# A change to a kernel

A Trainium2 kernel in raw Bass. Each change is traced through the code before it is run; then its result is given, and at the end why.

## The inputs

From the reference program:

~~~python
kernel_name = 'mk_recurrent_d2_jaxref_r8_50f9f7'
~~~

The reference program's inputs, by name, type and shape:

~~~text
L0_attn_x: float32 [8, 256, 256]
L0_attn_W_qkv: float32 [256, 768]
L0_attn_W_o: float32 [256, 256]
L0_ffn_W1: float32 [1024, 256]
L0_ffn_W2: float32 [256, 1024]
L0_ffn_W3: float32 [1024, 256]
L1_attn_wq: float32 [2048, 256]
L1_attn_wk: float32 [2048, 256]
L1_attn_wv: float32 [2048, 256]
L1_attn_wo: float32 [256, 2048]
L1_attn_q_norm_w: float32 [128]
L1_attn_k_norm_w: float32 [128]
L1_attn_rope_cos: float32 [256, 64]
L1_attn_rope_sin: float32 [256, 64]
L1_ffn_gate_w: float32 [16, 256]
L1_ffn_gate_b: float32 [16]
L1_ffn_w1_shared: float32 [256, 176]
L1_ffn_w2_shared: float32 [176, 256]
L1_ffn_w3_shared: float32 [256, 176]
L1_ffn_w1_routed: float32 [16, 256, 176]
L1_ffn_w2_routed: float32 [16, 176, 256]
L1_ffn_w3_routed: float32 [16, 256, 176]
~~~

## The kernel

This version passes the check below. Parts that the changes do not touch are left out, as marked.

~~~python
import concourse.bass as bass
from concourse import mybir
from contextlib import ExitStack
F32 = mybir.dt.float32
F32R = mybir.dt.float32r
BF16 = mybir.dt.bfloat16
ALU = mybir.AluOpType
ACT = mybir.ActivationFunctionType
AX = mybir.AxisListType
P = 128
NB, T, D = 8, 256, 256
# ... lines 12 to 20 stand in the diff
NU = H1 // 2
CAP = 50.0
NE, TOPK, HE = 16, 4, 176
NR = NE * HE // P
NC = NR + 2
# ... lines 26 to 32 stand in the diff
            return ctx.enter_context(nc.semaphore(name))
        def sb(name, shape, dt=F32, stack=ctx):
            return stack.enter_context(nc.sbuf_tensor(name, shape, dt))
        banks = [ctx.enter_context(nc.psum_tensor(f"bank{i}", [P, 512], F32)) for i in range(2)]
        trio = ctx.enter_context(nc.psum_tensor("trio", [P, 3, 512], F32))
        more = ctx.enter_context(nc.psum_tensor("more", [P, 3, 512], F32))
        xs_all = sb("x_all", [P, NT, D])
        probT = sb("probT", [P, NB * T], F32R)
        ident = sb("ident", [P, P])
        raw = sb("raw", [P, 2, 2048])
        qk_scale = sb("qk_scale", [P, H1])
        tri_mul = sb("tri_mul", [P, P])
        half_pow = sb("half_pow", [P, 8])
# ... lines 46 to 52 stand in the diff
        w2_a = sa("w2_a", [P, NJ * D])
# ... lines 54 to 66 stand in the diff
        pT0 = sa("pT0", [P, 3, GH, P])
        rden0 = sa("rden0", [P, NG, TT, GH])
        y0 = sa("y0", [P, TT, D])
        th0, hid = sa("th0", [P, 2, T]), sa("hid", [P, 2, T])
        hid_h, hid_l = sa("hid_h", [P, 4, T], F32R), sa("hid_l", [P, 4, T], F32R)
        wvo_h, wvo_l = sa("wvo_h", [P, 1280], F32R), sa("wvo_l", [P, 1280], F32R)
        gate_bias, before = sa("gate_bias", [P, NE]), sa("before", [P, NE, NE])
        st1, mv1, ve1, rs1 = sa("st1", [P, TT, 6]), sa("mv1", [P, TT, 2]), sa("ve1", [P, TT]), sa("rs1", [P, TT])
        waited = sa("waited", [P, 1])
# ... lines 76 to 113 left out
        x0_loaded, x_loaded, consts_loaded = sem("x0_loaded"), sem("x_loaded"), sem("consts_loaded")
        ident_loaded, w2_loaded = sem("ident_loaded"), sem("w2_loaded")
        raw_loaded = [sem("raw_loaded0"), sem("raw_loaded1")]
        out_stored = sem("out_stored")
        consts_made, rope_made, pow_made = sem("consts_made"), sem("rope_made"), sem("pow_made")
        wa_hi, wa_lo = sem("wa_hi"), sem("wa_lo")
        fw_step, fw_hi, fw_lo, fw_done, w2_hi, w2_lo = (sem(n) for n in (
            "fw_step", "fw_hi", "fw_lo", "fw_done", "w2_hi", "w2_lo"))
        xT0_ps, qk0_ps, v0_ps, s0_ps, pT0_ps, y0_ps, yT0_ps, o0_ps, up_ps, down_ps = (sem(n) for n in (
            "xT0_ps", "qk0_ps", "v0_ps", "s0_ps", "pT0_ps", "y0_ps", "yT0_ps", "o0_ps", "up_ps", "down_ps"))
        xT1_ps, lgT_ps, lg_ps, probT_ps = (sem(n) for n in ("xT1_ps", "lgT_ps", "lg_ps", "probT_ps"))
        xT0h_sb, v0_sb, exp0, pT0_sb, yT0h_sb, s0_sb, th0_sb, hidh_sb = (sem(n) for n in (
# ... lines 126 to 138 stand in the diff
        qk1_ps, v1_ps, qT1_ps, kT1_ps, s1_ps, y1_ps, yT1_ps, o1_ps = (sem(n) for n in (
            "qk1_ps", "v1_ps", "qT1_ps", "kT1_ps", "s1_ps", "y1_ps", "yT1_ps", "o1_ps"))
        xs_sb, sq_sb, v1_sb, qT1_sb, tanh1, exp1, yT1h_sb, bw_hi = (sem(n) for n in (
            "xs_sb", "sq_sb", "v1_sb", "qT1_sb", "tanh1", "exp1", "yT1h_sb", "bw_hi"))
        ssq_sb, msq_sb, rstd_sb, qn_sb, masked1 = (sem(n) for n in ("ssq_sb", "msq_sb", "rstd_sb", "qn_sb", "masked1"))
        kT1_sb, rden1_sb, y1_sb, yT1l_sb, acc1, bw_lo, v1_ones = (sem(n) for n in (
            "kT1_sb", "rden1_sb", "y1_sb", "yT1l_sb", "acc1", "bw_lo", "v1_ones"))
        up1_ps, gate_ps, prob_ps, down1_ps, gT_ps = (sem(n) for n in ("up1_ps", "gate_ps", "prob_ps", "down1_ps", "gT_ps"))
        h3_sb, u_sb, th1_sb, wu_sb, z1_sb, z1h_sb, z1l_sb, acc_sb = (sem(n) for n in (
# ... lines 148 to 154 stand in the diff
            eng.wait_ge(s, value)
# ... lines 156 to 175 stand in the diff
            sp.dma_start(cosT_sb[:], rope_cosT).then_inc(consts_loaded, 16)
            sp.dma_start(sinT_sb[:], rope_sinT).then_inc(consts_loaded, 16)
            sp.dma_start(xs_all[:, TT:NT // 2, :],
                         x[1:NB // 2].rearrange("b (t p) d -> p (b t) d", p=P)).then_inc(x_loaded, 16)
            sp.wait_ge(wa_hi, 1)
            sp.wait_ge(wa_lo, 1)
            sp.dma_start(raw[:, 0, :], pack_w1).then_inc(raw_loaded[0], 16)
            sp.wait_ge(wa_hi, 2)
            sp.wait_ge(wa_lo, 2)
            sp.dma_start(raw[:, 1, :], pack_w3).then_inc(raw_loaded[1], 16)
# ... lines 186 to 188 left out
            sp.wait_ge(wa_hi, 4)
            sp.wait_ge(wa_lo, 4)
            sp.wait_ge(fw_lo, 1)
            for n in range(2):
                sp.dma_start(raw[:, (A_LOADS + n) % 2, :], pack_attn[n]).then_inc(raw_loaded[(A_LOADS + n) % 2], 16)
            def store_norm(b):
                sp.wait_ge(xT1l_sb, b + 1)
                for s, part in enumerate((xT1h_c, xT1l_c)):
                    sp.dma_start(xT1_dram[s, bass.ds(b, 1)].rearrange("a p n -> p (a n)"),
                                 part[:].bitcast(F32).rearrange("p k t -> p (k t)")).then_inc(xT1_stored, 16)
            def load_norm(b):
                sp.wait_ge(xT1_stored, 32 * (b + 1) if b == NB - 1 else 32 * (NB - 1))
# ... lines 201 to 222 left out
            with sp.Fori(0, C_PAIRS // 2 - 1) as w:
                for n in range(2):
# ... lines 225 to 228 left out
                    sp.dma_start(raw[:, half, 0:1792],
                                 pack_moe[bass.ds(2 * w + n + 2, 1)].rearrange("a p n -> p (a n)"))\
                      .then_inc(raw_loaded[half], 16)
# ... lines 232 to 235 left out
            sp.wait_ge(out_stored, 16 * (NT // 2))
        @block.tensor
        def _(pe):
            def bank(n):
                return banks[n % 2]
            def three(o, wh, wl, mh, ml, first, last):
                pe.matmul(o, wh, mh, start=first, stop=False)
                pe.matmul(o, wl, mh, start=False, stop=False)
                return pe.matmul(o, wh, ml, start=False, stop=last)
# ... lines 245 to 251 left out
            def up(b, j):
                n = UP_BANK[j]
                o = banks[n][:, :].rearrange("p (g t) -> p g t", g=2)
                for g, (wh, wl) in enumerate(((w1_h, w1_l), (w3_h, w3_l))):
                    for k in range(KD):
                        last = three(o[:, g, :], wh[:, k, j * P:(j + 1) * P], wl[:, k, j * P:(j + 1) * P],
# ... lines 258 to 276 stand in the diff
                for i in blocks:
                    n = 3 * g + i
                    after(pe, pT0_sb, 12 * b + n - 1)
                    o = more[:, n % 2, :].rearrange("p (h q) -> p h q", h=GH)
                    for h in range(GH):
# ... lines 282 to 295 left out
            def down(b, j):
                pe.wait_ge(hidl_sb, 8 * b + j + 1)
                o = more[:, 2, :].rearrange("p (t d) -> p t d", t=TT)
                for t in range(TT):
                    c = slice(t * P, (t + 1) * P)
                    pe.matmul(o[:, t, :], hid_h[:, j % 4, c], w2_h[:, j, :], start=(j == 0 and t == 0), stop=False,
                              skip_group_check=True)
                    pe.matmul(o[:, t, :], hid_l[:, j % 4, c], w2_h[:, j, :], start=False, stop=False, skip_group_check=True)
                    last = pe.matmul(o[:, t, :], hid_h[:, j % 4, c], w2_l[:, j, :], start=False, stop=j == NJ - 1,
                                     skip_group_check=True)
# ... lines 306 to 313 left out
            def logits_T(b, n=0):
                pe.wait_ge(xT1l_sb, b + 1)
# ... lines 316 to 337 left out
            def project_out(b):
# ... lines 339 to 341 left out
                for tt in range(TT):
                    for k in range(KD):
                        c = slice(tt * P, (tt + 1) * P)
                        pe.matmul(o[:, tt, :], yT0h[:, k, c], wo[0][:, k, :], start=k == 0, stop=False)
# ... lines 346 to 357 stand in the diff
                o = banks[0][:, :].rearrange("p (t d) -> p t d", t=TT)
                wv = [w[:, 0:512].rearrange("p (k d) -> p k d", k=KD) for w in (wvo_h, wvo_l)]
                for tt in range(TT):
                    for k in range(KD):
                        c = slice(tt * P, (tt + 1) * P)
                        pe.matmul(o[:, tt, :], xT0h[:, k, c], wv[0][:, k, :], start=k == 0, stop=False)
                        pe.matmul(o[:, tt, :], xT0l[:, k, c], wv[0][:, k, :], start=False, stop=False)
                        last = pe.matmul(o[:, tt, :], xT0h[:, k, c], wv[1][:, k, :], start=False, stop=k == KD - 1)
                last.then_inc(v0_ps, 1)
            def batch(b, first, final):
                t = b - 1
                pe.wait_ge(xT0l_sb, b + 1)
                if first:
                    pe.wait_ge(wa_lo, 1)
# ... lines 372 to 393 stand in the diff
                pe.wait_ge(hid_sb, 8 * b + 1)
                up(b, 2)
                scores(b, 1)
                probs_T(b, 0, (0, 1))
                pe.wait_ge(hid_sb, 8 * b + 2)
# ... lines 399 to 401 left out
                pe.wait_ge(hid_sb, 8 * b + 3)
                up(b, 3)
                if first:
                    pe.wait_ge(fw_lo, 1)
                    pe.wait_ge(hid_sb, 4)
# ... lines 407 to 419 left out
                pe.wait_ge(hid_sb, 8 * b + 4)
# ... lines 421 to 673 left out
                        last = pe.transpose(o[:, t, k * P:(k + 1) * P], g_o[:, k, c:c + P], ident[:])
                last.then_inc(gT_ps, 1)
# ... lines 676 to 690 stand in the diff
                    for h in range(GH):
                        c = slice(h * P, (h + 1) * P)
                        if t == 0:
                            o, i = pex[:, 0, h, :], trio[:, 0, c]
                        else:
                            o, i = pex[:, 1:3, h, :], trio[:, 1:3, c]
# ... lines 697 to 705 left out
            def gate_tanh(b, j):
# ... lines 707 to 709 left out
                act.activation(th0[:, j % 2, :], banks[n][:, 0:T], ACT.Tanh, scale=0.5).then_inc(th0_sb, 1)
            def hidden_hi(b, j):
                act.wait_ge(hid_sb, 8 * b + j + 1)
                after(act, down_ps, 8 * b + j - 3)
                act.activation(hid_h[:, j % 4, :], hid[:, j % 2, :], ACT.Copy).then_inc(hidh_sb, 1)
# ... lines 715 to 719 left out
            def norm_T1(b, n=0):
# ... lines 721 to 723 left out
                act.activation(xT1h_c[:].rearrange("p k t -> p (k t)"), banks[n][:, :], ACT.Copy).then_inc(xT1h_sb, 1)
            def logits_T(b, n=0):
                act.wait_ge(lgT_ps, b + 1)
                act.activation(lgT[:], banks[n][:, 0:T], ACT.Copy).then_inc(lgT_sb, 1)
            def logits_tanh(b):
                act.wait_ge(lg_ps, b + 1)
                o = banks[1][:, 0:TT * P].rearrange("p (t e) -> p t e", t=TT)
                act.activation(r_th[:], o[:, :, 0:NE], ACT.Tanh, scale=0.5).then_inc(rth_sb, 1)
            def route_T(b, n=0):
                act.wait_ge(probT_ps, b + 1)
                act.activation(probT[:, bass.ds(b * T, T)], banks[n][:, 0:T], ACT.Copy).then_inc(probT_sb, 1)
            def project_out(b):
                act.wait_ge(o0_ps, b + 1)
                after(act, x1_sb, b)
                act.activation(s0[:].rearrange("p t d -> p (t d)"), banks[0][:, :], ACT.Copy).then_inc(s0_sb, 1)
            def ffn_hi(n, w):
                raw_ready(act, n)
                act.activation(w[:].rearrange("p k c -> p (k c)"), raw[:, n % 2, :], ACT.Copy).then_inc(wa_hi, 1)
            def batch(b, first, final):
# ... lines 743 to 756 stand in the diff
                               ACT.Copy).then_inc(v0_sb, 1)
                if first:
                    ffn_hi(3, w3_h)
                gate_tanh(b, 0)
# ... lines 761 to 766 stand in the diff
                if not first:
                    norm_T1(t)
                probs_T(b, 0, (2,))
                exps(b, 1)
                if first:
# ... lines 772 to 777 stand in the diff
                    for i in range(4):
                        act.wait_ge(fw_done, i + 1)
                        act.activation(w2_h[:, 2 * i:2 * i + 2, :].rearrange("p j d -> p (j d)"), banks[i % 2][:, :],
                                       ACT.Copy, scale=0.5 * float(FF) ** -0.5).then_inc(w2_hi, 1)
# ... lines 782 to 803 left out
                    norm_T0(b + 1)
                hidden_hi(b, 7)
# ... lines 806 to 811 stand in the diff
            with act.Fori(1, NB - 1) as b:
# ... lines 813 to 816 left out
            def unit_hi(v, par, q):
                raw_half = (A_LOADS + par) % 2
                if q == 0:
                    act.wait_ge(raw_loaded[raw_half], (v - par) * 8 + 16 * ((A_LOADS + par) // 2 + 1))
                    after(act, o1_ps, NB * (v - 1))
                c = slice(512 * q, 512 * q + 512)
                act.activation(bw_h[:, par, c], raw[:, raw_half, c], ACT.Copy).then_inc(bw_hi, 1)
            def scores_exp(n, i):
# ... lines 825 to 827 left out
                for h in range(2):
                    act.activation(pT1[:, r, h, 0:T], trio[:, 0, h * T:(h + 1) * T], ACT.Tanh,
                                   scale=rstd[:, r, 2 + h:3 + h])
                    last = act.activation(pT1[:, r, h, T:T + P], trio[:, 1, h * P:(h + 1) * P], ACT.Tanh,
                                          scale=rstd[:, r, 6 + h:7 + h])
                last.then_inc(tanh1, 1)
            def step(n, i, first, last_unit, next_unit):
                def live(lag):
                    return not first or i >= lag
                for tt in range(TT):
# ... lines 838 to 840 left out
                    act.activation(xs[:, i % 2, tt, :, :, :].rearrange("p s h e -> p (s h e)"), banks[tt][:, :],
                                   ACT.Copy).then_inc(xs_sb, 1)
# ... lines 843 to 938 left out
        def _(dve):
# ... lines 940 to 945 left out
            def lo(out, full, hi):
                return dve.tensor_tensor(out=out, in0=full, in1=f32(hi), op=ALU.subtract)
# ... lines 948 to 966 left out
            def normalise(b, xn, mv, rs, rs_sem, xn_sem):
                dve.wait_ge(rs_sem, b + 1)
                for t in range(TT):
                    dve.tensor_scalar(out=xn[:, t, :], in0=tile(b, t), scalar1=mv[:, t, 0:1], scalar2=rs[:, t:t + 1],
                                      op0=ALU.subtract, op1=ALU.mult).then_inc(xn_sem, 1)
            stats(0, st0, mv0, ve0, st0_sb, mv0_sb, ve0_sb)
# ... lines 973 to 988 stand in the diff
                                  axis=AX.X, op=ALU.max, negate=True).then_inc(max0, 1)
                dve.tensor_reduce(out=nmax[:, g, 1, :], in_=trio[:, 1:3, :].rearrange("p c (h k) -> p h c k", h=GH),
                                  axis=AX.XY, op=ALU.max, negate=True).then_inc(max0, 1)
            def hidden(b, j):
# ... lines 993 to 995 left out
                dve.scalar_tensor_tensor(out=th0[:, r, :], in0=th0[:, r, :], scalar=1.0, in1=banks[n][:, 0:T],
                                         op0=ALU.add, op1=ALU.mult).then_inc(z0_sb, 1)
                dve.wait_ge(z0_sb, 8 * b + j + 1)
                after(dve, hidl_sb, 8 * b + j - 1)
                dve.tensor_tensor(out=hid[:, r, :], in0=banks[n][:, T:2 * T], in1=th0[:, r, :], op=ALU.mult)\
                   .then_inc(hid_sb, 1)
            def heads_out(b, g):
# ... lines 1003 to 1005 left out
                dve.reciprocal(out=rden0[:, g, :, :], in_=o[:, :, :, E0]).then_inc(rden0_sb, 1)
# ... lines 1007 to 1016 left out
            def gate_s(b):
                dve.wait_ge(gf_sb, b + 1)
                dve.wait_ge(s0_sb, b + 1)
                dve.tensor_tensor(out=gate0[:], in0=gate0[:], in1=s0[:], op=ALU.mult).then_inc(sgf_sb, 1)
            def residual(b):
                dve.wait_ge(sgf_sb, b + 1)
                dve.scalar_tensor_tensor(out=seq(b), in0=gate0[:], scalar=0.5, in1=seq(b), op0=ALU.mult, op1=ALU.add)\
                   .then_inc(x1_sb, 1)
# ... lines 1025 to 1028 left out
            def router(b):
# ... lines 1030 to 1055 left out
                lo(r_split[:, :, NE:2 * NE], r_p[:], r_split[:, :, 0:NE]).then_inc(split_sb, 1)
            def butterfly(k):
# ... lines 1058 to 1064 left out
                dve.tensor_tensor(out=o[:, :, k % 2, :], in0=i[:, :, 0, :], in1=i[:, :, 1, :],
                                  op=(ALU.add, ALU.subtract)[k % 2]).then_inc(fw_step, 1)
            def hadamard_lo():
# ... lines 1068 to 1070 left out
                for i in range(4):
                    dve.wait_ge(w2_hi, i + 1)
                    c = slice(2 * i, 2 * i + 2)
                    dve.scalar_tensor_tensor(out=w2_l[:, c, :].rearrange("p j d -> p (j d)"), in0=banks[i % 2][:, :],
                                             scalar=0.5 * float(FF) ** -0.5,
                                             in1=f32(w2_h[:, c, :]).rearrange("p j d -> p (j d)"),
                                             op0=ALU.mult, op1=ALU.subtract).then_inc(w2_lo, 1)
            def batch(b, first, final):
# ... lines 1079 to 1081 left out
                        butterfly(k)
                def ffn_lo(n, wl, wh):
# ... lines 1084 to 1110 stand in the diff
                hidden(b, 2)
                beside(3, 4)
                maxima(b, 1)
# ... lines 1114 to 1120 stand in the diff
                hidden(b, 4)
                maxima(b, 2)
# ... lines 1123 to 1138 left out
                lo(yT0l[:].rearrange("p k t -> p (k t)"), banks[0][:, :], yT0h[:].rearrange("p k t -> p (k t)"))\
                    .then_inc(yT0l_sb, 1)
            norm_T0(0)
# ... lines 1142 to 1147 stand in the diff
            dve.tensor_copy(hadamard_r[:], hadamard[:])
            dve.tensor_scalar(out=gate_bias[:], in0=gate_bias[:], scalar1=0.5, scalar2=None, op0=ALU.add)\
# ... lines 1150 to 1156 left out
            def unit_lo(v, par, q):
# ... lines 1158 to 1160 left out
                lo(bw_l[:, par, c], raw[:, half, c], bw_h[:, par, c]).then_inc(bw_lo, 1)
            def squares(n, i, tt):
                dve.wait_ge(xs_sb, 2 * n + tt + 1)
                x_qk = xs[:, i % 2, tt, :, :, :].rearrange("p s h e -> p (s h e)")
                dve.tensor_tensor(out=sq[:, tt, :], in0=x_qk, in1=x_qk, op=ALU.mult).then_inc(sq_sb, 1)
                dve.wait_ge(sq_sb, 2 * n + tt + 1)
                dve.tensor_reduce(out=ssq[:, i % 2, tt, :], in_=sq[:, tt, :].rearrange("p (h e) -> p h e", h=4),
                                  axis=AX.X, op=ALU.add).then_inc(ssq_sb, 1)
            def mean_squares(n, i):
                dve.wait_ge(ssq_sb, 2 * n + 2)
                dve.tensor_scalar(out=msq[:, i % 2, :], in0=ssq[:, i % 2, :, :].rearrange("p t h -> p (t h)"),
                                  scalar1=1.0 / E1, scalar2=RMS_EPS, op0=ALU.mult, op1=ALU.add).then_inc(msq_sb, 1)
            def key_T(n, i, unit):
                dve.wait_ge(kT1_ps, n + 1)
                dve.tensor_tensor(out=kT1[:, i % 2, :, :], in0=more[:, 2, :].rearrange("p (h t) -> p h t", h=2),
                                  in1=qk_scale[:, bass.ds(2 * unit, 2)].unsqueeze(2).to_broadcast([P, 2, T]),
                                  op=ALU.mult).then_inc(kT1_sb, 1)
# ... lines 1178 to 1256 left out
            def four_chunks(w, first, final):
                for i in range(16):
# ... lines 1259 to 1281 left out
                    else:
                        dve.wait_ge(wu_sb, m + 1)
                        dve.wait_ge(th1_sb, m + 1)
                        dve.scalar_tensor_tensor(out=z1[:, r, :], in0=th1[:, r, :], scalar=1.0, in1=w_u[:, r, :],
                                                 op0=ALU.add, op1=ALU.mult).then_inc(z1_sb, 1)
# ... lines 1287 to 1295 left out
            for n in range(NBLK):
                dve.wait_ge(tho_sb, n + 1)
                after(dve, gT_ps, 2 * n)
                dve.scalar_tensor_tensor(out=g_o[:], in0=th_o[:], scalar=1.0, in1=acc[:, :, n * BLK:(n + 1) * BLK],
                                         op0=ALU.add, op1=ALU.mult).then_inc(go_sb, 1)
                for b in (2 * n, 2 * n + 1):
                    dve.wait_ge(gT_ps, b + 1)
                    s = s_acc[:, 2 * b:2 * b + 2, :].rearrange("p t d -> p (t d)")
                    dve.tensor_tensor(out=s, in0=banks[b % 2][:, :], in1=s, op=ALU.mult).then_inc(so_sb, 1)
                    dve.wait_ge(so_sb, b + 1)
                    xb = xs_all[:, 2 * b:2 * b + 2, :].rearrange("p t d -> p (t d)")
                    dve.scalar_tensor_tensor(out=xb, in0=s, scalar=0.25, in1=xb, op0=ALU.mult, op1=ALU.add)\
                       .then_inc(o_sb_made, 1)
# ... lines 1309 to 1315 stand in the diff
                pool.wait_ge(ve_sem, b + 1)
                pool.tensor_tensor(out=rs[:], in0=ve[:], in1=half_pow[:, 0:TT], op=ALU.pow).then_inc(rs_sem, 1)
# ... lines 1318 to 1342 stand in the diff
                    hidden_lo(b, j)
                if not final:
                    inverse_root(b + 1, ve0, rs0, ve0_sb, rs0_sb)
                for j in range(5, NJ):
# ... lines 1347 to 1349 left out
            pool.tensor_tensor(out=cosT_sb[:], in0=cosT_sb[:], in1=cosT_sb[:], op=ALU.mult).then_inc(rope_made, 1)
            pool.tensor_tensor(out=sinT_sb[:], in0=sinT_sb[:], in1=sinT_sb[:], op=ALU.mult).then_inc(rope_made, 1)
            pool.wait_ge(rope_made, 2)
            pool.tensor_tensor(out=cosT_sb[:], in0=cosT_sb[:], in1=sinT_sb[:], op=ALU.add).then_inc(rope_made, 1)
            pool.wait_ge(rope_made, 3)
            pool.tensor_tensor(out=cosT_sb[:], in0=cosT_sb[:], in1=col[0], op=ALU.mult).then_inc(rope_made, 1)
            pool.wait_ge(rope_made, 4)
            pool.tensor_tensor(out=cosT_sb[:], in0=cosT_sb[:], in1=col[1], op=ALU.mult).then_inc(rope_made, 1)
            pool.wait_ge(rope_made, 5)
            pool.tensor_scalar(out=qk_scale[:], in0=cosT_sb[:], scalar1=float(E1) ** -0.5 / CAP, scalar2=0.0,
                               op0=ALU.mult, op1=ALU.add).then_inc(rope_made, 1)
# ... lines 1361 to 1376 left out
            def mask(n, i):
                pool.wait_ge(exp1, n + 1)
                p = pT1[:, i % 2, :, :].rearrange("p h (c t) -> p h c t", c=3)[:, :, ::2, :]
                pool.tensor_tensor(out=p, in0=p, in1=tri_mul[:].unsqueeze(1).unsqueeze(1).to_broadcast([P, 2, 2, P]),
                                   op=ALU.mult).then_inc(masked1, 1)
# ... lines 1382 to 1401 left out
def _layouts(x, W_qkv, W_o, W1, W2, W3, wq, wk, wv, wo, gate_w, w1s, w2s, w3s, w1r, w2r, w3r):
    import numpy as np
# ... lines 1404 to 1414 stand in the diff
    attn = []
    for n in range(NU):
        r = slice(2 * E1 * n, 2 * E1 * (n + 1))
        both = np.concatenate([wq[r].T, wk[r].T], 1)
        attn.append(np.concatenate([chunks(both).reshape(P, -1), chunks(np.ascontiguousarray(wv[r].T)).reshape(P, -1),
                                    chunks(np.ascontiguousarray(wo[:, r].T)).reshape(P, -1)], 1))
# ... lines 1421 to 1429 left out
    expert_rows = np.zeros((P, NC * P), f)
    for e in range(NE):
        expert_rows[[e, NE + e], e * HE:(e + 1) * HE] = 1
    moe = []
    for n in range(NC // 2):
# ... lines 1435 to 1441 stand in the diff
                pack_attn=np.stack(attn), pack_moe=np.stack(moe))
def _rotations(rope_cos, rope_sin):
    import numpy as np
    return {n: np.repeat(np.asarray(v)[:H1].T, 2, axis=0) for n, v in (("rope_cosT", rope_cos), ("rope_sinT", rope_sin))}
def _constants():
    import numpy as np
    f = np.float32
    r = np.arange(P)
    hadamard = np.array([[1.0]])
# ... lines 1451 to 1466 stand in the diff
           L1_ffn_gate_w, L1_ffn_gate_b, L1_ffn_w1_shared, L1_ffn_w2_shared, L1_ffn_w3_shared, L1_ffn_w1_routed,
           L1_ffn_w2_routed, L1_ffn_w3_routed):
    import numpy as np
    import concourse.bacc as bacc
    from concourse.bass_utils import run_bass_kernel_spmd
    a = [np.asarray(v) for v in (L0_attn_x, L0_attn_W_qkv, L0_attn_W_o, L0_ffn_W1, L0_ffn_W2, L0_ffn_W3, L1_attn_wq,
# ... lines 1473 to 1484 left out
~~~

## The check

Each version is built for the chip and then run in the instruction-level simulator with its race detector on. The run must end, and the outputs must be finite and agree with the reference within bounds. A version can fail by a data race, a semaphore race, a deadlock, NaN or inf, wrong values, a read of memory that it has not written, or a refusal by the build. The simulator fills memory that was never written with NaN and refuses most reads of bytes that still belong to an earlier tile.

## Change 1, to the kernel above

~~~diff
--- before.py
+++ after.py
@@ -12,9 +12,10 @@
 TT, KD = T // P, D // P
 NT = NB * TT
 H0, E0 = 16, 16
-HP = 32
-NG = H0 * HP // P
-GH = H0 // NG
+GH = 4
+NG = H0 // GH
+GR = GH * E0
+KR = GR + 2
 FF = 1024
 NJ = FF // P
 H1, E1 = 16, 128
@@ -26,7 +27,7 @@
 NBLK, BLK = 4, 512
 LN_EPS, RMS_EPS = 1e-5, 1e-6
 def build(nc, x, pack_qk, pack_vo, pack_w1, pack_w3, pack_w2, pack_attn, pack_moe, gate_b, q_norm, k_norm,
-          rope_cosT, rope_sinT, ident_c, hadamard_c, tri_add_c, tri_mul_c, alibi_q_c, alibi_k_c, before_c, out):
+          rope_cosT, rope_sinT, ident_c, hadamard_c, tri_add_c, tri_mul_c, alibi_q_c, alibi_k_c, head_mask_c, before_c, out):
     ctx = ExitStack()
     with ctx:
         def sem(name):
@@ -46,7 +47,7 @@
         a_stack = ExitStack()
         def sa(name, shape, dt=F32):
             return sb(name, shape, dt, a_stack)
-        wqk_h, wqk_l = sa("wqk_h", [P, 2, KD, 512], F32R), sa("wqk_l", [P, 2, KD, 512], F32R)
+        wqk_h, wqk_l = sa("wqk_h", [P, KD, NG * P], F32R), sa("wqk_l", [P, KD, NG * P], F32R)
         w1_h, w1_l = sa("w1_h", [P, KD, FF], F32R), sa("w1_l", [P, KD, FF], F32R)
         w3_h, w3_l = sa("w3_h", [P, KD, FF], F32R), sa("w3_l", [P, KD, FF], F32R)
         w2_h, w2_l = sa("w2_h", [P, NJ, D], F32R), sa("w2_l", [P, NJ, D], F32R)
@@ -54,13 +55,14 @@
         hadamard, hadamard_r = sa("hadamard", [P, P]), sa("hadamard_r", [P, P], F32R)
         ident_b, tri_add = sa("ident_b", [P, P], BF16), sa("tri_add", [P, GH, P], BF16)
         tri_add32 = sa("tri_add32", [P, P])
-        alibi_q, alibi_k = sa("alibi_q", [P, NG]), sa("alibi_k", [P, T])
+        head_mask = sa("head_mask", [P, GH])
         cosT_sb, sinT_sb, norm_w = sa("cosT_sb", [P, H1]), sa("sinT_sb", [P, H1]), sa("norm_w", [P, 2])
         st0, mv0, ve0, rs0 = sa("st0", [P, TT, 6]), sa("mv0", [P, TT, 2]), sa("ve0", [P, TT]), sa("rs0", [P, TT])
         xn0 = sa("xn0", [P, TT, D])
         xT0h, xT0l = sa("xT0h", [P, KD, T], F32R), sa("xT0l", [P, KD, T], F32R)
-        qT0, kT0 = sa("qT0", [P, 2, T]), sa("kT0", [P, NG, T])
-        qz0 = sa("qz0", [P, NG, GH, T])
+        qT0h, qT0l = sa("qT0h", [P, NG, T], F32R), sa("qT0l", [P, NG, T], F32R)
+        kT0, kz0 = sa("kT0", [P, 2, T]), sa("kz0", [P, GH, T])
+        kz0h, kz0l = sa("kz0h", [P, 2, GH, T], F32R), sa("kz0l", [P, 2, GH, T], F32R)
         v0 = sa("v0", [P, TT, H0, E0 + 1])
         nmax = sa("nmax", [P, NG, 2, GH])
         pex = sa("pex", [P, 3, GH, P])
@@ -126,13 +128,13 @@
             "xT0h_sb", "v0_sb", "exp0", "pT0_sb", "yT0h_sb", "s0_sb", "th0_sb", "hidh_sb"))
         thf_sb, xT1h_sb, lgT_sb, rth_sb, probT_sb = (sem(n) for n in (
             "thf_sb", "xT1h_sb", "lgT_sb", "rth_sb", "probT_sb"))
-        qT0_sb, qz0_sb, qz0_zero, xT1_stored = (sem(n) for n in (
-            "qT0_sb", "qz0_sb", "qz0_zero", "xT1_stored"))
+        kT0_sb, qT0h_sb, qT0l_sb, kz0_sb, kz0h_sb, kz0l_sb, alibi_hi, alibi_lo, xT1_stored = (sem(n) for n in (
+            "kT0_sb", "qT0h_sb", "qT0l_sb", "kz0_sb", "kz0h_sb", "kz0l_sb", "alibi_hi", "alibi_lo", "xT1_stored"))
         xT1_loaded = [sem(f"xT1_loaded{b}") for b in range(NB)]
         st0_sb, mv0_sb, ve0_sb, rs0_sb, xn0_sb = (sem(n) for n in ("st0_sb", "mv0_sb", "ve0_sb", "rs0_sb", "xn0_sb"))
         st1_sb, mv1_sb, ve1_sb, rs1_sb, xn1_sb = (sem(n) for n in ("st1_sb", "mv1_sb", "ve1_sb", "rs1_sb", "xn1_sb"))
-        xT0l_sb, xT1l_sb, qk0_sb, max0, z0_sb, hid_sb, hidl_sb = (sem(n) for n in (
-            "xT0l_sb", "xT1l_sb", "qk0_sb", "max0", "z0_sb", "hid_sb", "hidl_sb"))
+        xT0l_sb, xT1l_sb, max0, z0_sb, hid_sb, hidl_sb = (sem(n) for n in (
+            "xT0l_sb", "xT1l_sb", "max0", "z0_sb", "hid_sb", "hidl_sb"))
         rden0_sb, y0_sb, yT0l_sb, gf_sb, sgf_sb, x1_sb, route, split_sb = (sem(n) for n in (
             "rden0_sb", "y0_sb", "yT0l_sb", "gf_sb", "sgf_sb", "x1_sb", "route", "split_sb"))
         split_hi = sem("split_hi")
@@ -148,7 +150,7 @@
             "h3_sb", "u_sb", "th1_sb", "wu_sb", "z1_sb", "z1h_sb", "z1l_sb", "acc_sb"))
         cw_hi, cw_lo, rows_made, tho_sb, go_sb, so_sb, o_sb_made = (sem(n) for n in (
             "cw_hi", "cw_lo", "rows_made", "tho_sb", "go_sb", "so_sb", "o_sb_made"))
-        N_CONST = 11
+        N_CONST = 12
         def after(eng, s, value):
             if isinstance(value, int) and value <= 0:
                 return
@@ -156,20 +158,23 @@
         A_LOADS, C_PAIRS = 4, NC // 2
         def raw_ready(eng, n):
             eng.wait_ge(raw_loaded[n % 2], 16 * (n // 2 + 1))
-        QK_BANK = (1, 1, 0, 1)
         UP_BANK = (1, 0, 1, 1, 1, 1, 0, 1)
         MIX_BANK = (0, 0, 1, 1)
+        alibi_q = kz0[GR:KR, :, :].rearrange("p h t -> p (h t)")
+        alibi_k = xs_all[GR:KR, NT // 2:NT, :].rearrange("p t d -> p (t d)")
         block = ctx.enter_context(nc.Block())
         @block.sync
         def _(sp):
             sp.dma_start(xs_all[:, 0:TT, :], x[0].rearrange("(t p) d -> p t d", p=P)).then_inc(x0_loaded, 16)
             sp.dma_start(ident[:], ident_c).then_inc(ident_loaded, 16)
-            sp.dma_start(raw[:, 0, :], pack_qk).then_inc(raw_loaded[0], 16)
+            sp.dma_start(raw[:, 0, 0:KD * NG * P], pack_qk).then_inc(raw_loaded[0], 16)
             sp.dma_start(raw[:, 1, 0:1280], pack_vo).then_inc(raw_loaded[1], 16)
             sp.dma_start(w2_a[:], pack_w2).then_inc(w2_loaded, 16)
-            for dst, src in ((alibi_q, alibi_q_c), (alibi_k, alibi_k_c), (tri_add32, tri_add_c),
+            for dst, src in ((head_mask, head_mask_c), (tri_add32, tri_add_c),
                              (hadamard, hadamard_c), (tri_mul, tri_mul_c), (before, before_c)):
                 sp.dma_start(dst[:], src).then_inc(consts_loaded, 16)
+            sp.dma_start(alibi_q, alibi_q_c).then_inc(consts_loaded, 16)
+            sp.dma_start(alibi_k, alibi_k_c).then_inc(consts_loaded, 16)
             sp.dma_start(gate_bias[:], gate_b.partition_broadcast(P)).then_inc(consts_loaded, 16)
             sp.dma_start(norm_w[:, 0:1], q_norm).then_inc(consts_loaded, 16)
             sp.dma_start(norm_w[:, 1:2], k_norm).then_inc(consts_loaded, 16)
@@ -258,19 +263,19 @@
                                      xT0h[:, k, :], xT0l[:, k, :], k == 0, k == KD - 1)
                 last.then_inc(up_ps, 1)
             def scores(b, g):
-                pe.wait_ge(qz0_sb, 4 * b + g + 1)
-                pe.wait_ge(qk0_sb, 4 * b + g + 1)
+                pe.wait_ge(kz0l_sb, 4 * b + g + 1)
+                pe.wait_ge(qT0l_sb, 2 * b + g // 2 + 1)
                 after(pe, exp0, 4 * b + g)
-                for t in range(TT):
-                    pe.matmul(trio[:, 2 * t, :], ident_b[:], tri_add[:].rearrange("p h k -> p (h k)"),
-                              start=True, stop=False, skip_group_check=True)
-                    for h in range(GH):
-                        last = pe.matmul(trio[:, 2 * t, h * P:(h + 1) * P], qz0[:, g, h, t * P:(t + 1) * P],
-                                         kT0[:, g, t * P:(t + 1) * P], start=False, stop=h == GH - 1,
-                                         skip_group_check=True)
-                for h in range(GH):
-                    last = pe.matmul(trio[:, 1, h * P:(h + 1) * P], qz0[:, g, h, P:T], kT0[:, g, 0:P],
-                                     start=True, stop=True)
+                for i, (qt, kt) in enumerate(((0, 0), (1, 0), (1, 1))):
+                    o, c = trio[:, i, :], slice(qt * P, (qt + 1) * P)
+                    q = [v[0:KR, g, c] for v in (qT0h, qT0l)]
+                    k = [v[0:KR, g % 2, :, kt * P:(kt + 1) * P] for v in (kz0h, kz0l)]
+                    if qt == kt:
+                        pe.matmul(o, ident_b[:], tri_add[:].rearrange("p h k -> p (h k)"), start=True, stop=False)
+                    o = o.rearrange("p (h k) -> p h k", h=GH)
+                    pe.matmul(o, q[0], k[0], start=qt != kt, stop=False)
+                    pe.matmul(o, q[0], k[1], start=False, stop=False)
+                    last = pe.matmul(o, q[1], k[0], start=False, stop=True)
                 last.then_inc(s0_ps, 1)
             def probs_T(b, g, blocks):
                 pe.wait_ge(exp0, 4 * b + g + 1)
@@ -346,12 +351,12 @@
                         pe.matmul(o[:, tt, :], yT0l[:, k, c], wo[0][:, k, :], start=False, stop=False)
                         last = pe.matmul(o[:, tt, :], yT0h[:, k, c], wo[1][:, k, :], start=False, stop=k == KD - 1)
                 last.then_inc(o0_ps, 1)
-            def queries_keys(b, g):
-                o = banks[QK_BANK[g]][:, :].rearrange("p (s t) -> p s t", s=2)
-                for s in range(2):
+            def queries_keys(b, pair):
+                o = banks[1][:, :].rearrange("p (g t) -> p g t", g=2)
+                for n in range(2):
+                    c = slice((2 * pair + n) * P, (2 * pair + n + 1) * P)
                     for k in range(KD):
-                        c = slice(g * P, (g + 1) * P)
-                        last = three(o[:, s, :], wqk_h[:, s, k, c], wqk_l[:, s, k, c], xT0h[:, k, :], xT0l[:, k, :],
+                        last = three(o[:, n, :], wqk_h[:, k, c], wqk_l[:, k, c], xT0h[:, k, :], xT0l[:, k, :],
                                      k == 0, k == KD - 1)
                 last.then_inc(qk0_ps, 1)
             def values(b):
@@ -372,22 +377,19 @@
                 queries_keys(b, 0)
                 if not first:
                     project_out(t)
-                pe.wait_ge(qk0_sb, 4 * b + 1)
+                pe.wait_ge(qT0l_sb, 2 * b + 1)
                 queries_keys(b, 1)
                 after(pe, s0_sb, b)
-                queries_keys(b, 2)
-                pe.wait_ge(qk0_sb, 4 * b + 2)
-                queries_keys(b, 3)
-                pe.wait_ge(qk0_sb, 4 * b + 3)
                 if first:
                     pe.wait_ge(wa_lo, 2)
                 values(b)
                 if first:
                     pe.wait_ge(consts_made, 1)
+                    pe.wait_ge(alibi_lo, 2)
                 scores(b, 0)
                 if first:
                     pe.wait_ge(wa_lo, 4)
-                pe.wait_ge(qk0_sb, 4 * b + 4)
+                pe.wait_ge(qT0l_sb, 2 * b + 2)
                 up(b, 0)
                 pe.wait_ge(v0_sb, b + 1)
                 up(b, 1)
@@ -676,15 +678,23 @@
         @block.scalar
         def _(act):
             raw_ready(act, 0)
-            act.activation(wqk_h[:].rearrange("p s k c -> p (s k c)"), raw[:, 0, :], ACT.Copy).then_inc(wa_hi, 1)
+            act.activation(wqk_h[:].rearrange("p k c -> p (k c)"), raw[:, 0, 0:KD * NG * P], ACT.Copy).then_inc(wa_hi, 1)
             def norm_T0(b):
                 act.wait_ge(xT0_ps, b + 1)
                 act.activation(xT0h[:].rearrange("p k t -> p (k t)"), banks[0][:, :], ACT.Copy).then_inc(xT0h_sb, 1)
-            def group_q(b, g):
-                act.wait_ge(qk0_ps, 4 * b + g + 1)
-                after(act, qz0_sb, 4 * b + g - 1)
-                act.activation(qT0[:, g % 2, :], banks[QK_BANK[g]][:, 0:T], ACT.Copy, scale=float(E0) ** -0.5)\
-                   .then_inc(qT0_sb, 1)
+            def queries_keys(b, pair):
+                act.wait_ge(qk0_ps, 2 * b + pair + 1)
+                after(act, kz0_sb, 4 * b + 2 * pair)
+                act.activation(kT0[0:GR, :, :].rearrange("p g t -> p (g t)"), banks[1][GR:2 * GR, :], ACT.Copy)\
+                   .then_inc(kT0_sb, 1)
+                after(act, s0_ps, 4 * (b - 1) + 2 * pair + 2)
+                act.activation(qT0h[0:GR, 2 * pair:2 * pair + 2, :].rearrange("p g t -> p (g t)"),
+                               banks[1][0:GR, :], ACT.Copy).then_inc(qT0h_sb, 1)
+            def head_keys(b, g):
+                act.wait_ge(kz0_sb, 4 * b + g + 1)
+                after(act, s0_ps, 4 * b + g - 1)
+                act.activation(kz0h[0:GR, g % 2, :, :].rearrange("p h t -> p (h t)"),
+                               kz0[0:GR, :, :].rearrange("p h t -> p (h t)"), ACT.Copy).then_inc(kz0h_sb, 1)
             def exps(b, g):
                 act.wait_ge(max0, 8 * b + 2 * g + 2)
                 for t in range(TT):
@@ -743,14 +753,14 @@
                 t = b - 1
                 if not first:
                     gate_out(t)
-                group_q(b, 0)
+                queries_keys(b, 0)
                 if not first:
                     project_out(t)
-                group_q(b, 1)
+                head_keys(b, 0)
+                queries_keys(b, 1)
                 if first:
                     ffn_hi(2, w1_h)
-                group_q(b, 2)
-                group_q(b, 3)
+                head_keys(b, 1)
                 act.wait_ge(v0_ps, b + 1)
                 after(act, y0_ps, 4 * b)
                 act.activation(v0[:, :, :, 0:E0], banks[0][:, :].rearrange("p (t h e) -> p t h e", t=TT, h=H0),
@@ -761,6 +771,7 @@
                 exps(b, 0)
                 gate_tanh(b, 1)
                 hidden_hi(b, 0)
+                head_keys(b, 2)
                 hidden_hi(b, 1)
                 gate_tanh(b, 2)
                 probs_T(b, 0, (0, 1))
@@ -772,6 +783,7 @@
                     act.wait_ge(fw_step, 6)
                     act.activation(w2_h[:].rearrange("p j d -> p (j d)"), raw[:, 1, :], ACT.Copy).then_inc(fw_hi, 1)
                 hidden_hi(b, 2)
+                head_keys(b, 3)
                 gate_tanh(b, 3)
                 hidden_hi(b, 3)
                 if first:
@@ -806,6 +818,11 @@
                 act.wait_ge(yT0_ps, b + 1)
                 act.activation(yT0h[:].rearrange("p k t -> p (k t)"), banks[0][:, :], ACT.Copy).then_inc(yT0h_sb, 1)
             norm_T0(0)
+            act.wait_ge(consts_loaded, 16 * N_CONST)
+            act.activation(qT0h[GR:KR, :, :].rearrange("p g t -> p (g t)"), alibi_q, ACT.Copy)\
+               .then_inc(alibi_hi, 1)
+            act.activation(kz0h[GR:KR, :, :, :].rearrange("p g h t -> p (g h t)"),
+                           alibi_k, ACT.Copy).then_inc(alibi_hi, 1)
             raw_ready(act, 1)
             act.activation(wvo_h[:], raw[:, 1, 0:1280], ACT.Copy).then_inc(wa_hi, 1)
             batch(0, True, False)
@@ -973,16 +990,25 @@
             normalise(0, xn0, mv0, rs0, rs0_sb, xn0_sb)
             raw_ready(dve, 0)
             dve.wait_ge(wa_hi, 1)
-            lo(wqk_l[:].rearrange("p s k c -> p (s k c)"), raw[:, 0, :], wqk_h[:].rearrange("p s k c -> p (s k c)"))\
+            lo(wqk_l[:].rearrange("p k c -> p (k c)"), raw[:, 0, 0:KD * NG * P], wqk_h[:].rearrange("p k c -> p (k c)"))\
                 .then_inc(wa_lo, 1)
             def norm_T0(b):
                 dve.wait_ge(xT0h_sb, b + 1)
                 lo(xT0l[:].rearrange("p k t -> p (k t)"), banks[0][:, :], xT0h[:].rearrange("p k t -> p (k t)"))\
                     .then_inc(xT0l_sb, 1)
-            def group_k(b, g):
-                dve.wait_ge(qT0_sb, 4 * b + g + 1)
-                dve.tensor_tensor(out=kT0[:, g, :], in0=banks[QK_BANK[g]][:, T:2 * T], in1=alibi_k[:], op=ALU.add)\
-                   .then_inc(qk0_sb, 1)
+            def head_keys(b, g):
+                dve.wait_ge(kT0_sb, 2 * b + g // 2 + 1)
+                after(dve, kz0l_sb, 4 * b + g)
+                dve.tensor_tensor(out=kz0[0:GR, :, :], in0=kT0[0:GR, g % 2, :].unsqueeze(1).to_broadcast([GR, GH, T]),
+                                  in1=head_mask[0:GR, :].unsqueeze(2).to_broadcast([GR, GH, T]), op=ALU.mult)\
+                   .then_inc(kz0_sb, 1)
+            def head_keys_lo(b, g):
+                dve.wait_ge(kz0h_sb, 4 * b + g + 1)
+                lo(kz0l[0:GR, g % 2, :, :], kz0[0:GR, :, :], kz0h[0:GR, g % 2, :, :]).then_inc(kz0l_sb, 1)
+            def queries_lo(b, pair):
+                dve.wait_ge(qT0h_sb, 2 * b + pair + 1)
+                lo(qT0l[0:GR, 2 * pair:2 * pair + 2, :].rearrange("p g t -> p (g t)"), banks[1][0:GR, :],
+                   qT0h[0:GR, 2 * pair:2 * pair + 2, :].rearrange("p g t -> p (g t)")).then_inc(qT0l_sb, 1)
             def maxima(b, g):
                 dve.wait_ge(s0_ps, 4 * b + g + 1)
                 dve.tensor_reduce(out=nmax[:, g, 0, :], in_=trio[:, 0, :].rearrange("p (h k) -> p h k", h=GH),
@@ -1084,27 +1110,30 @@
                     dve.wait_ge(wa_hi, n + 1)
                     lo(wl[:].rearrange("p k c -> p (k c)"), raw[:, n % 2, :], wh[:].rearrange("p k c -> p (k c)"))\
                         .then_inc(wa_lo, 1)
-                group_k(b, 0)
                 if not first:
                     gate_out(t)
-                group_k(b, 1)
+                head_keys(b, 0)
+                queries_lo(b, 0)
+                head_keys_lo(b, 0)
+                head_keys(b, 1)
                 if first:
                     ffn_lo(2, w1_l, w1_h)
                 else:
                     gate_s(t)
-                group_k(b, 2)
-                if not first:
-                    residual(t)
-                group_k(b, 3)
+                queries_lo(b, 1)
+                head_keys_lo(b, 1)
                 if first:
                     ffn_lo(3, w3_l, w3_h)
                 else:
+                    residual(t)
                     stats(t, st1, mv1, ve1, st1_sb, mv1_sb, ve1_sb, b)
                 maxima(b, 0)
                 beside(0)
                 hidden(b, 0)
                 beside(1)
+                head_keys(b, 2)
                 hidden(b, 1)
+                head_keys_lo(b, 2)
                 beside(2)
                 if not first:
                     normalise(t, xn1, mv1, rs1, rs1_sb, xn1_sb)
@@ -1114,7 +1143,9 @@
                 if not first:
                     norm_T1(t)
                 beside(5)
+                head_keys(b, 3)
                 hidden(b, 3)
+                head_keys_lo(b, 3)
                 if first:
                     hadamard_lo()
                 heads_out(b, 0)
@@ -1142,6 +1173,12 @@
             raw_ready(dve, 1)
             dve.wait_ge(wa_hi, 2)
             lo(wvo_l[:], raw[:, 1, 0:1280], wvo_h[:]).then_inc(wa_lo, 1)
+            dve.wait_ge(alibi_hi, 2)
+            lo(qT0l[GR:KR, :, :].rearrange("p g t -> p (g t)"), alibi_q,
+               qT0h[GR:KR, :, :].rearrange("p g t -> p (g t)")).then_inc(alibi_lo, 1)
+            lo(kz0l[GR:KR, :, :, :].rearrange("p g h t -> p (g h t)"),
+               alibi_k,
+               kz0h[GR:KR, :, :, :].rearrange("p g h t -> p (g h t)")).then_inc(alibi_lo, 1)
             dve.wait_ge(consts_loaded, 16 * N_CONST)
             dve.tensor_copy(ident_b[:], ident[:])
             dve.tensor_copy(tri_add[:], tri_add32[:].unsqueeze(1).to_broadcast([P, GH, P]))
@@ -1309,7 +1346,6 @@
         @block.gpsimd
         def _(pool):
             pool.memset(half_pow[:], -0.5).then_inc(pow_made, 1)
-            pool.memset(qz0[:].rearrange("p g h t -> p (g h t)"), 0.0).then_inc(qz0_zero, 1)
             pool.memset(v0[:, :, :, E0:E0 + 1], 1.0).then_inc(pow_made, 1)
             pool.memset(r_split[:].bitcast(F32).rearrange("p t e -> p (t e)"), 0.0).then_inc(pow_made, 1)
             def inverse_root(b, ve, rs, ve_sem, rs_sem):
@@ -1318,25 +1354,12 @@
             pool.wait_ge(pow_made, 3)
             inverse_root(0, ve0, rs0, ve0_sb, rs0_sb)
             pool.wait_ge(consts_loaded, 16 * N_CONST)
-            pool.wait_ge(qz0_zero, 1)
-            def one_head_q(b, g):
-                pool.wait_ge(qT0_sb, 4 * b + g + 1)
-                after(pool, s0_ps, 4 * (b - 1) + g + 1)
-                for h in range(GH):
-                    r = slice(HP * h, HP * h + HP)
-                    last = pool.tensor_tensor(out=qz0[r, g, h, :], in0=qT0[r, g % 2, :],
-                                              in1=alibi_q[r, g:g + 1].to_broadcast([HP, T]), op=ALU.add)
-                last.then_inc(qz0_sb, 1)
             def hidden_lo(b, j):
                 pool.wait_ge(hidh_sb, 8 * b + j + 1)
                 pool.tensor_tensor(out=hid_l[:, j % 4, :], in0=hid[:, j % 2, :], in1=hid_h[:, j % 4, :].bitcast(F32),
                                    op=ALU.subtract).then_inc(hidl_sb, 1)
             def batch(b, first, final):
                 t = b - 1
-                after(pool, hidl_sb, NJ * b)
-                for g in range(NG):
-                    one_head_q(b, g)
-                pool.wait_ge(qz0_sb, NG * b + NG)
                 if not first:
                     inverse_root(t, ve1, rs1, ve1_sb, rs1_sb)
                 for j in range(5):
@@ -1404,11 +1427,7 @@
     f = np.float32
     def chunks(w):
         return w.reshape(w.shape[0] // P, P, w.shape[1]).transpose(1, 0, 2)
-    qk = []
-    for s in range(2):
-        w = np.zeros((D, H0, HP), f)
-        w[:, :, :E0] = W_qkv[:, s * D:(s + 1) * D].reshape(D, H0, E0)
-        qk.append(chunks(w.reshape(D, H0 * HP)).reshape(P, -1))
+    qk = chunks(W_qkv[:, :2 * D].reshape(D, 2, NG, GR).transpose(0, 2, 1, 3).reshape(D, 2 * D)).reshape(P, -1)
     gate = np.zeros((D, P), f)
     gate[:, :NE] = gate_w.T
     vo = [chunks(np.ascontiguousarray(w)).reshape(P, -1) for w in (W_qkv[:, 2 * D:], W_o, gate)]
@@ -1435,7 +1454,7 @@
         c = slice(2 * P * n, 2 * P * (n + 1))
         moe.append(np.concatenate([chunks(np.ascontiguousarray(w[:, c])).reshape(P, -1) for w in up] +
                                   [chunks(dn[c]).reshape(P, -1), expert_rows[:, c]], 1))
-    return dict(pack_qk=np.concatenate(qk, 1), pack_vo=np.concatenate(vo, 1),
+    return dict(pack_qk=qk, pack_vo=np.concatenate(vo, 1),
                 pack_w1=chunks(np.ascontiguousarray(W1.T)).reshape(P, -1),
                 pack_w3=chunks(np.ascontiguousarray(W3.T)).reshape(P, -1),
                 pack_w2=chunks(np.ascontiguousarray(W2.T)).reshape(P, -1),
@@ -1451,16 +1470,18 @@
     while hadamard.shape[0] < P:
         hadamard = np.block([[hadamard, hadamard], [hadamard, -hadamard]])
     slopes = f(2.0) ** (f(-8.0) / np.arange(1, H0 + 1, dtype=f))
-    alibi_q, alibi_k = np.zeros((P, NG), f), np.zeros((P, T), f)
+    alibi_q, alibi_k = np.zeros((2, NG, T), f), np.zeros((2, 2, GH, T), f)
     for g in range(NG):
-        for h in range(GH):
-            alibi_q[HP * h + E0, g] = slopes[g * GH + h]
+        alibi_q[g // 2, g] = 1
+        alibi_k[g // 2, g % 2] = slopes[g * GH:(g + 1) * GH, None] * np.arange(T, dtype=f)
+    head_mask = np.zeros((P, GH), f)
     for h in range(GH):
-        alibi_k[HP * h + E0] = np.arange(T)
+        head_mask[h * E0:(h + 1) * E0, h] = f(E0) ** f(-0.5)
     before = np.broadcast_to((np.arange(NE)[None, :] < np.arange(NE)[:, None]), (P, NE, NE))
     return dict(ident_c=np.eye(P, dtype=f), hadamard_c=hadamard.astype(f),
                 tri_add_c=np.where(r[None, :] <= r[:, None], 0.0, -1e30).astype(f),
-                tri_mul_c=(r[:, None] <= r[None, :]).astype(f), alibi_q_c=alibi_q, alibi_k_c=alibi_k,
+                tri_mul_c=(r[:, None] <= r[None, :]).astype(f), alibi_q_c=alibi_q.reshape(2, -1),
+                alibi_k_c=alibi_k.reshape(2, -1), head_mask_c=head_mask,
                 before_c=np.ascontiguousarray(before, f))
 def kernel(L0_attn_x, L0_attn_W_qkv, L0_attn_W_o, L0_ffn_W1, L0_ffn_W2, L0_ffn_W3, L1_attn_wq, L1_attn_wk,
            L1_attn_wv, L1_attn_wo, L1_attn_q_norm_w, L1_attn_k_norm_w, L1_attn_rope_cos, L1_attn_rope_sin,
~~~

### Trace

1. Inventory in diff order.
   - Constants: GH=4, NG=4, GR=64, KR=66. `build` gains `head_mask_c`.
   - Buffers: wqk_h/l shrink to [P,2,512]. alibi tiles, qT0 and qz0 go. head_mask, qT0h/l, kz0 and kz0h/l come, and kT0 becomes [P,2,T].
   - Semaphores: qT0_sb, qz0_sb, qz0_zero and qk0_sb go. Nine names are declared, and N_CONST becomes 12.
   - Sync: `alibi_q` is a view of kz0[64:66] and `alibi_k` a view of xs_all[64:66, 8:16]. The DMA list changes.
   - PE: scores uses hi/lo products over 66 rows. queries_keys runs twice per batch, on bank 1.
   - ACT and DVE: new queries_keys, head_keys, queries_lo, head_keys_lo and alibi splits.
   - Pool: one_head_q and its waits are removed.
   - Host: new packing, alibi arrays and head_mask.

2. Constant count. Five DMAs stand in the loop, then alibi_q and alibi_k, then gate_bias, two norm_w, cos and sin: 12 × 16 = 192, which equals 16·N_CONST. Shapes: kz0 row 4·256 = 1024 against alibi_q (2, 4·256). xs_all half row 8·256 = 2048 against alibi_k (2, 2·4·256). Both match.

3. Space. Removed per partition: 8 KiB of wqk, 2 of qT0, 4 of old kT0, 16 of qz0, 1 of alibi_k. Added: 8 of qT0h/l, 2 of kT0, 4 of kz0, 16 of kz0h/l. That is 31 out and 30 in, so there is no growth.

4. Values. The host puts group g's 64 query columns at g·128 and its keys at g·128+64, so bank 1 rows 0:64 are q and 64:128 are k. head_mask keeps 16 rows of one head and scales by 0.25. Row 64+g//2 of q is 1 for group g, and the matching k row holds slope·position in slot g%2. For g=3, q row 65 is 1 and k row 65, slot 1, holds group 3's slopes; row 64 of q is 0, so group 1's slopes there vanish. The score is 0.25·q·k + slope·k, as before. Three products drop only lo·lo.

5. Operand legality. Matmul contracts partitions 0:66, moving size 4·128 = 512, output one bank. For i=0 and 2, ident×tri_add starts the group over the whole bank. For i=1, `start=qt != kt` is True on the first product. DVE inputs kT0 and head_mask start at partition 0; the alibi split's inputs both start at 64, so quadrants agree. ACT copies banks[1][64:128] to partitions 0:64, both quadrant starts. Each DVE op has at most one PSUM input.

6. Bank 1. queries_keys(b,1) waits `qT0l_sb, 2 * b + 1`. queries_lo waited on qT0h, which ACT issues after the kT0 copy on its strict FIFO, so all three readers are finished. up(b,0) waits 2b+2 in the same way. Could values(b) hit an unread bank 0? Projection's reader is covered by `after(pe, s0_sb, b)`; for b=0 norm_T0 is covered by xT0l_sb.

7. Reuse of kz0h/l. ACT head_keys(b,g) waits s0_ps 4b+g-1. For b=1, g=0 that is 3, scores(0,2), the last user of slot 0. For b=1, g=3 it is 6, scores(1,1). The last trip b=7, g=3 waits 30, scores(7,1). DVE's lo follows kz0h, so it inherits this. kz0 is rewritten only after kz0l_sb 4b+g, and that lo itself followed ACT's read.

8. Reuse of kT0 and qT0. ACT pair 1 waits kz0_sb 4b+2, both pair 0 masks. qT0h pair 0 waits s0_ps 4b-2, pair 1 waits 4b. For b=1 these are 2 and 4, exactly the scores that read each half.

9. Does the cross wait deadlock? ACT order is pair 0, project_out, head_keys 0, pair 1 needing kz0_sb 2. DVE order is head_keys 0, queries_lo 0, head_keys_lo 0, head_keys 1. None needs ACT's pair 1. PE releases pair 1 from qT0l 1. For group 2, DVE masks before hidden(b,1), ACT rounds after hidden_hi(b,0), and DVE's lo comes after hidden(b,1), whose tanh ACT issued earlier. For group 3, ACT reaches head_keys after hidden_hi(b,2). In batch 0 its earlier fw_step 6 sits beside DVE's butterflies; `beside(5)` precedes DVE's head_keys(b,3), and the exact split of butterflies is left out. The added DVE mask waits only for kT0 2 and kz0l 3, already reachable.

10. Removed Pool waits. They belonged to one_head_q, which is removed with them.

11. Alibi first reads. ACT waits 192 on consts_loaded, then writes the hi rows; DVE waits alibi_hi 2; PE waits alibi_lo 2 before scores(0,0). Later writes to these tiles touch rows 0:64 only, so rows 64:66 survive every batch. kz0's alibi_q rows are untouched by the mask.

12. Can x's second half land on alibi_k too early? The printed x DMA covers tiles 2:8 only. The load of tiles 8:16 is in left-out sync lines (186 to 188, or 201 to 222). After `sp.wait_ge(wa_lo, 2)` the DVE still has the alibi_k lo to issue, because wvo_l's increment precedes it. A load placed there with only those waits would race. After wa_lo 4 it would be ordered, since ffn_lo follows the alibi split. No printed line wrongly orders it, and none closes it; no sync wait on alibi_lo was added.

13. Weighing. Counts, slots, banks and mathematics close on printed lines. The riskiest new access is DVE's read of alibi_k in xs_all. The fill side is closed by `act.wait_ge(consts_loaded, 16 * N_CONST)` followed by alibi_hi 2, while the later overwrite depends on hidden placement. The forecast is a pass, with a data race there as the main alternative.

Verdict before the run: it passes the check (chance of passing: 62 in 100).

### Result

The version passed the check.

## Why change 1 passed

A near version deadlocked:

~~~text
DeadlockException: Deadlock detected!
simulate(): machine quiescent with 30 timeline(s) still parked — deadlock:
  core 0 I-10164: parked on SemWait { wait: SyncWait { sync_type: semaphore, id: 140, ant_name: Some("hidh_sb"), wait_mode: sem_ge_imm, wait_value: Some(1), wait_reg: None }, receive_overhead_ns: 35 }
  core 0 I-286: parked on SemWait { wait: SyncWait { sync_type: semaphore, id: 112, ant_name: Some("wa_lo"), wait_mode: sem_ge_imm, wait_value: Some(4), wait_reg: None }, receive_overhead_ns: 12 }
[cut]
~~~

From that version to this one:

~~~diff
--- before.py
+++ after.py
@@ -1116,9 +1116,9 @@
                 queries_lo(b, 0)
                 head_keys_lo(b, 0)
+                head_keys(b, 1)
                 if first:
                     ffn_lo(2, w1_l, w1_h)
                 else:
                     gate_s(t)
-                head_keys(b, 1)
                 queries_lo(b, 1)
                 head_keys_lo(b, 1)
~~~

Batch 0 could most easily have broken where ACT and DVE hand work back and forth. ACT issues `head_keys(b, 0)`, `queries_keys(b, 1)`, then `ffn_hi(2, w1_h)`. Its second `queries_keys` overwrites kT0, so `after(act, kz0_sb, 4 * b + 2 * pair)` demands kz0_sb 2, which only DVE's `head_keys(b, 1)` supplies. This version issues that call before `ffn_lo(2, w1_l, w1_h)`.

The near version issued it after. There `ffn_lo` waits at `dve.wait_ge(wa_hi, n + 1)` for 3. The third wa_hi increment is ACT's `ffn_hi(2, w1_h)`, behind the kz0_sb wait. Each in-order queue holds what the other needs.

The message fits: wa_lo stops at 2, so a wait for 4 parks, likely PE's before `up(b, 0)`. Without that, no hidden unit starts, and hidh_sb 1 parks, likely Pool's `hidden_lo`. The cut message does not print the two waits of the cycle; they follow from the code, which supplies the deciding rule. In later batches the call would sit behind `gate_s(t)` instead, whose s0_sb comes from ACT's `project_out(t)`, issued before the second `queries_keys`; no such cycle arises there (not run).

On a chip. No chip run of this version is shown, and a pass in the simulator leaves that open.

The trace in hindsight. The forecast was right. Step 9 decided it: ACT's pair 1 is "needing kz0_sb 2", and the DVE order it lists puts "head_keys 1" directly after head_keys_lo 0. It did not mention `ffn_hi(2, w1_h)` and `ffn_lo(2, w1_l, w1_h)`, the pair that makes this order necessary.

Recounting gives 12 constant DMAs, 31 KiB out against 30 KiB in, and s0_ps waits of 3, 6 and 30.

Steps 9, 10 and 12 left points open on lines left out: the butterfly split, the x1_sb wait inside stats, and the load of the second half of x. The pass settles these for the simulator only. Step 13 ranked the alibi_k overwrite riskiest; the near run shows the narrower margin was the DVE issue order.

To carry over. When a change adds a buffer-reuse wait between two in-order engines that also exchange one-time setup work, list both queues for the first batch and check that the releasing instruction is issued before any wait on work queued behind the reuse wait.
